# Reordering the first chunk's prologue across ScalarE, TensorE and VectorE so the layer-0 scan starts earlier

A Trainium2 kernel in raw Bass, reviewed for correctness before it was run.

## The reference

~~~python
import numpy as np
import jax
import jax.numpy as jnp
def _softmax(x, axis=-1):
    return jax.nn.softmax(x, axis=axis)
def _gelu(x):
    return jax.nn.gelu(x, approximate=True)
def _silu(x):
    return jax.nn.silu(x)
def _sigmoid(x):
    return jax.nn.sigmoid(x)
def _layernorm(x, axis=-1, eps=1e-05):
    m = jnp.mean(x, axis=axis, keepdims=True)
    v = jnp.var(x, axis=axis, keepdims=True)
    return (x - m) / jnp.sqrt(v + eps)
def _scatter_add(tgt, idx, src, axis=0):
    return tgt.at[idx].add(src)
def _segment_sum(src, seg, n):
    return jax.ops.segment_sum(src, seg, n)
kernel_name = 'mk_adaln_d2_jaxref_r8_339e1a'
def setup_inputs(seed: int=0):
    np.random.seed(seed)
    _w = jnp.asarray
    def _L0_attn_setup():
        import jax, jax.numpy as jnp
        import numpy as np
        B_, L_, DM, DIN, N_, K_, R_ = (1, 128, 128, 256, 16, 4, 64)
        key = jax.random.key(seed)
        ks = jax.random.split(key, 10)
        rn = lambda k, shape, s: jax.random.normal(k, shape, jnp.float32) * s
        dt_min, dt_max = (0.001, 0.1)
        u = jax.random.uniform(ks[6], (DIN,), jnp.float32)
        dt = jnp.exp(u * (np.log(dt_max) - np.log(dt_min)) + np.log(dt_min))
        b_dt = dt + jnp.log(-jnp.expm1(-dt))
        A_log = jnp.log(jnp.broadcast_to(jnp.arange(1, N_ + 1, dtype=jnp.float32), (DIN, N_)))
        return {'x': rn(ks[0], (B_, L_, DM), 1.0), 'W_in': rn(ks[1], (2 * DIN, DM), 0.02), 'conv_w': rn(ks[2], (DIN, K_), 0.1), 'conv_b': rn(ks[3], (DIN,), 0.02), 'W_x': rn(ks[4], (R_ + 2 * N_, DIN), 0.02), 'W_dt': rn(ks[5], (DIN, R_), R_ ** (-0.5)), 'b_dt': b_dt, 'A_log': A_log, 'D_param': jnp.ones((DIN,), jnp.float32), 'W_out': rn(ks[7], (DM, DIN), 0.02)}
    _L0_attn_in = _L0_attn_setup()
    def _L0_ffn_setup():
        import jax, jax.numpy as jnp
        import numpy as np
        B, N, C, F, E, K = (2, 256, 128, 512, 8, 2)
        key = jax.random.key(seed)
        k = jax.random.split(key, 6)
        xavier1 = float(np.sqrt(6.0 / (C + F)))
        xavier2 = float(np.sqrt(6.0 / (F + C)))
        return {'x': jax.random.normal(k[0], (B, N, C), dtype=jnp.float32), 'router_w': jax.random.normal(k[1], (E, C), dtype=jnp.float32) * 0.01, 'w1': jax.random.uniform(k[2], (E, F, C), dtype=jnp.float32, minval=-xavier1, maxval=xavier1), 'b1': jnp.zeros((E, F), dtype=jnp.float32), 'w2': jax.random.uniform(k[3], (E, C, F), dtype=jnp.float32, minval=-xavier2, maxval=xavier2), 'b2': jnp.zeros((E, C), dtype=jnp.float32)}
    _L0_ffn_in = _L0_ffn_setup()
    _L0_c = _w((lambda *s: np.random.randn(*s).astype(np.float32) * 0.05)(2, 128))
    _L0_wmod = _w((lambda *s: np.random.randn(*s).astype(np.float32) * 0.05)(128, 6 * 128) * 128 ** (-0.5))
    def _L1_attn_setup():
        import jax, jax.numpy as jnp
        import numpy as np
        B, L, D, N = (4, 512, 128, 128)
        EPS = 1e-05
        def _gated_scan(A, b):
            def combine(c1, c2):
                a1, u1 = c1
                a2, u2 = c2
                return (a1 * a2, a2 * u1 + u2)
            _, h = jax.lax.associative_scan(combine, (A, b), axis=1)
            return h
        key = jax.random.key(seed)
        ks = jax.random.split(key, 8)
        s = 0.02
        return {'x': jax.random.normal(ks[0], (B, L, D), jnp.float32), 'rms_weight': jnp.ones((D,), jnp.float32), 'w_A': jax.random.normal(ks[1], (D, N), jnp.float32) * s, 'b_A': jnp.zeros((N,), jnp.float32), 'w_x': jax.random.normal(ks[2], (D, N), jnp.float32) * s, 'w_sidegate': jax.random.normal(ks[3], (D, N), jnp.float32) * s, 'w_output': jax.random.normal(ks[4], (D, N), jnp.float32) * s, 'w_o': jax.random.normal(ks[5], (N, D), jnp.float32) * s}
    _L1_attn_in = _L1_attn_setup()
    def _L1_ffn_setup():
        import jax, jax.numpy as jnp
        import numpy as np
        TOPK = 2
        EPS = 1e-06
        key = jax.random.key(seed)
        ks = jax.random.split(key, 8)
        b, t, d, h, n = (2, 128, 128, 256, 16)
        x = jax.random.normal(ks[0], (b, t, d), dtype=jnp.float32)
        router_w = jax.random.normal(ks[1], (n, d), dtype=jnp.float32) * (1.0 / np.sqrt(d))
        router_bias = jnp.zeros((n,), dtype=jnp.float32)
        bank_mag = jax.random.normal(ks[2], (n, d, h), dtype=jnp.float32) * (1.0 / np.sqrt(d))
        bank_freq = jax.random.uniform(ks[3], (n, d, h), dtype=jnp.float32, minval=0.5, maxval=2.0) * (1.0 / np.sqrt(d))
        bank_phase = jax.random.uniform(ks[4], (n, h), dtype=jnp.float32, minval=-0.3, maxval=0.3)
        bank_down = jax.random.normal(ks[5], (n, h, d), dtype=jnp.float32) * (1.0 / np.sqrt(h))
        norm_w = jnp.ones((d,), dtype=jnp.float32)
        return {'x': x, 'router_w': router_w, 'router_bias': router_bias, 'bank_mag': bank_mag, 'bank_freq': bank_freq, 'bank_phase': bank_phase, 'bank_down': bank_down, 'norm_w': norm_w}
    _L1_ffn_in = _L1_ffn_setup()
    _L1_c = _w((lambda *s: np.random.randn(*s).astype(np.float32) * 0.05)(2, 128))
    _L1_wmod = _w((lambda *s: np.random.randn(*s).astype(np.float32) * 0.05)(128, 6 * 128) * 128 ** (-0.5))
    _d = {'L0_attn_x': _L0_attn_in['x'], 'L0_attn_W_in': _L0_attn_in['W_in'], 'L0_attn_conv_w': _L0_attn_in['conv_w'], 'L0_attn_conv_b': _L0_attn_in['conv_b'], 'L0_attn_W_x': _L0_attn_in['W_x'], 'L0_attn_W_dt': _L0_attn_in['W_dt'], 'L0_attn_b_dt': _L0_attn_in['b_dt'], 'L0_attn_A_log': _L0_attn_in['A_log'], 'L0_attn_D_param': _L0_attn_in['D_param'], 'L0_attn_W_out': _L0_attn_in['W_out'], 'L0_ffn_router_w': _L0_ffn_in['router_w'], 'L0_ffn_w1': _L0_ffn_in['w1'], 'L0_ffn_b1': _L0_ffn_in['b1'], 'L0_ffn_w2': _L0_ffn_in['w2'], 'L0_ffn_b2': _L0_ffn_in['b2'], 'L0_c': _L0_c, 'L0_wmod': _L0_wmod, 'L1_attn_rms_weight': _L1_attn_in['rms_weight'], 'L1_attn_w_A': _L1_attn_in['w_A'], 'L1_attn_b_A': _L1_attn_in['b_A'], 'L1_attn_w_x': _L1_attn_in['w_x'], 'L1_attn_w_sidegate': _L1_attn_in['w_sidegate'], 'L1_attn_w_output': _L1_attn_in['w_output'], 'L1_attn_w_o': _L1_attn_in['w_o'], 'L1_ffn_router_w': _L1_ffn_in['router_w'], 'L1_ffn_router_bias': _L1_ffn_in['router_bias'], 'L1_ffn_bank_mag': _L1_ffn_in['bank_mag'], 'L1_ffn_bank_freq': _L1_ffn_in['bank_freq'], 'L1_ffn_bank_phase': _L1_ffn_in['bank_phase'], 'L1_ffn_bank_down': _L1_ffn_in['bank_down'], 'L1_ffn_norm_w': _L1_ffn_in['norm_w'], 'L1_c': _L1_c, 'L1_wmod': _L1_wmod}
    _x0 = _d['L0_attn_x']
    _d['L0_attn_x'] = jax.random.normal(jax.random.fold_in(jax.random.key(seed), 1), (2, 1024, 128), dtype=_x0.dtype)
    del _x0
    return _d
def reference(L0_attn_x, L0_attn_W_in, L0_attn_conv_w, L0_attn_conv_b, L0_attn_W_x, L0_attn_W_dt, L0_attn_b_dt, L0_attn_A_log, L0_attn_D_param, L0_attn_W_out, L0_ffn_router_w, L0_ffn_w1, L0_ffn_b1, L0_ffn_w2, L0_ffn_b2, L0_c, L0_wmod, L1_attn_rms_weight, L1_attn_w_A, L1_attn_b_A, L1_attn_w_x, L1_attn_w_sidegate, L1_attn_w_output, L1_attn_w_o, L1_ffn_router_w, L1_ffn_router_bias, L1_ffn_bank_mag, L1_ffn_bank_freq, L1_ffn_bank_phase, L1_ffn_bank_down, L1_ffn_norm_w, L1_c, L1_wmod):
    def _L0_attn_ref(x, W_in, conv_w, conv_b, W_x, W_dt, b_dt, A_log, D_param, W_out):
        import jax, jax.numpy as jnp
        import numpy as np
        B_, L_, DM, DIN, N_, K_, R_ = (1, 128, 128, 256, 16, 4, 64)
        Din, K = conv_w.shape
        R = W_dt.shape[1]
        N = A_log.shape[1]
        xz = jnp.einsum('bld,ed->ble', x, W_in)
        xs, z = jnp.split(xz, 2, axis=-1)
        xt = jnp.transpose(xs, (0, 2, 1))
        xc = jax.lax.conv_general_dilated(xt, conv_w[:, None, :], (1,), [(K - 1, 0)], feature_group_count=Din)
        xc = jnp.transpose(xc, (0, 2, 1)) + conv_b
        xc = jax.nn.silu(xc)
        x_dbl = jnp.einsum('bld,ed->ble', xc, W_x)
        dt, Bm, Cm = jnp.split(x_dbl, [R, R + N], axis=-1)
        dt = jax.nn.softplus(jnp.einsum('blr,dr->bld', dt, W_dt) + b_dt)
        A = -jnp.exp(A_log)
        A_bar = jnp.exp(dt[..., None] * A)
        Bu = dt[..., None] * Bm[:, :, None, :] * xc[..., None]
        def comb(e1, e2):
            a1, b1 = e1
            a2, b2 = e2
            return (a2 * a1, a2 * b1 + b2)
        _, h_all = jax.lax.associative_scan(comb, (A_bar, Bu), axis=1)
        y = jnp.einsum('bldn,bln->bld', h_all, Cm) + D_param * xc
        y = y * jax.nn.silu(z)
        return jnp.einsum('bld,ed->ble', y, W_out)
    def _L0_ffn_ref(x, router_w, w1, b1, w2, b2):
        import jax, jax.numpy as jnp
        import numpy as np
        B, N, C, F, E, K = (2, 256, 128, 512, 8, 2)
        Bb, Nn, Cc = x.shape
        x_flat = x.reshape(-1, Cc)
        logits = jnp.einsum('tc,ec->te', x_flat, router_w)
        probs = jax.nn.softmax(logits, axis=-1)
        top_w, top_idx = jax.lax.top_k(probs, K)
        top_w = top_w / (jnp.sum(top_w, axis=-1, keepdims=True) + 1e-09)
        h = jnp.einsum('tc,efc->tef', x_flat, w1) + b1[None]
        h = jax.nn.relu(h)
        y = jnp.einsum('tef,ecf->tec', h, w2) + b2[None]
        sel = jnp.take_along_axis(y, top_idx[:, :, None], axis=1)
        out = jnp.einsum('tkc,tk->tc', sel, top_w)
        return out.reshape(Bb, Nn, Cc)
    def _L1_attn_ref(x, rms_weight, w_A, b_A, w_x, w_sidegate, w_output, w_o):
        import jax, jax.numpy as jnp
        import numpy as np
        B, L, D, N = (4, 512, 128, 128)
        EPS = 1e-05
        def _gated_scan(A, b):
            def combine(c1, c2):
                a1, u1 = c1
                a2, u2 = c2
                return (a1 * a2, a2 * u1 + u2)
            _, h = jax.lax.associative_scan(combine, (A, b), axis=1)
            return h
        residual = x
        norm = jnp.sqrt(jnp.mean(x * x, axis=-1, keepdims=True) + EPS)
        xn = x * (rms_weight / norm)
        A = jax.nn.sigmoid(jnp.einsum('bld,dn->bln', xn, w_A) + b_A)
        x_el = jnp.einsum('bld,dn->bln', xn, w_x)
        sidegate = jax.nn.sigmoid(jnp.einsum('bld,dn->bln', xn, w_output))
        gate = jax.nn.sigmoid(jnp.einsum('bld,dn->bln', xn, w_sidegate))
        h = _gated_scan(A, x_el * sidegate)
        y = gate * h
        return jnp.einsum('bln,nd->bld', y, w_o) + residual
    def _L1_ffn_ref(x, router_w, router_bias, bank_mag, bank_freq, bank_phase, bank_down, norm_w):
        import jax, jax.numpy as jnp
        import numpy as np
        TOPK = 2
        EPS = 1e-06
        b, t, d = x.shape
        scores = jnp.einsum('btd,nd->btn', x, router_w) + router_bias
        topv, topi = jax.lax.top_k(scores, TOPK)
        weights = jax.nn.softmax(topv, axis=-1)
        fx = x.reshape(b * t, d)
        mag = jnp.einsum('td,ndh->tnh', fx, bank_mag)
        freq = jnp.einsum('td,ndh->tnh', fx, bank_freq)
        hidden = jnp.tanh(mag) * jnp.cos(jax.nn.softplus(freq) + 0.1 + bank_phase[None, :, :])
        out_all = jnp.einsum('tnh,nhd->tnd', hidden, bank_down)
        ti = topi.reshape(b * t, TOPK)
        sel = jnp.take_along_axis(out_all, ti[:, :, None], axis=1)
        out = jnp.einsum('tkd,tk->td', sel, weights.reshape(b * t, TOPK)).reshape(b, t, d)
        out = out * jax.lax.rsqrt(jnp.mean(out * out, axis=-1, keepdims=True) + EPS) * norm_w
        return out
    x = L0_attn_x
    mod = (_silu(L0_c) @ L0_wmod).reshape(L0_c.shape[0], 6, 1, -1)
    sa, ca, ga, sb, cb, gb = (mod[:, 0], mod[:, 1], mod[:, 2], mod[:, 3], mod[:, 4], mod[:, 5])
    ga = (2 * (ga >= 0) - 1) * jnp.maximum(jnp.abs(ga), 0.25)
    gb = (2 * (gb >= 0) - 1) * jnp.maximum(jnp.abs(gb), 0.25)
    h = _layernorm(x, axis=-1) * (1 + ca) + sa
    x = x + ga * _L0_attn_ref(h, L0_attn_W_in, L0_attn_conv_w, L0_attn_conv_b, L0_attn_W_x, L0_attn_W_dt, L0_attn_b_dt, L0_attn_A_log, L0_attn_D_param, L0_attn_W_out)
    h = _layernorm(x, axis=-1) * (1 + cb) + sb
    x = x + gb * _L0_ffn_ref(h, L0_ffn_router_w, L0_ffn_w1, L0_ffn_b1, L0_ffn_w2, L0_ffn_b2)
    mod = (_silu(L1_c) @ L1_wmod).reshape(L1_c.shape[0], 6, 1, -1)
    sa, ca, ga, sb, cb, gb = (mod[:, 0], mod[:, 1], mod[:, 2], mod[:, 3], mod[:, 4], mod[:, 5])
    ga = (2 * (ga >= 0) - 1) * jnp.maximum(jnp.abs(ga), 0.25)
    gb = (2 * (gb >= 0) - 1) * jnp.maximum(jnp.abs(gb), 0.25)
    h = _layernorm(x, axis=-1) * (1 + ca) + sa
    x = x + ga * _L1_attn_ref(h, L1_attn_rms_weight, L1_attn_w_A, L1_attn_b_A, L1_attn_w_x, L1_attn_w_sidegate, L1_attn_w_output, L1_attn_w_o)
    h = _layernorm(x, axis=-1) * (1 + cb) + sb
    x = x + gb * _L1_ffn_ref(h, L1_ffn_router_w, L1_ffn_router_bias, L1_ffn_bank_mag, L1_ffn_bank_freq, L1_ffn_bank_phase, L1_ffn_bank_down, L1_ffn_norm_w)
    return x
_drawn_inputs = setup_inputs
def setup_inputs(seed=0):
    import zlib
    import numpy as np
    out = dict(_drawn_inputs(seed))
    spreads = {'L0_attn_D_param': (1.0, 0.2),
     'L0_ffn_b1': (0.0, 0.1),
     'L0_ffn_b2': (0.0, 0.1),
     'L1_attn_rms_weight': (1.0, 0.2),
     'L1_attn_b_A': (0.0, 0.1),
     'L1_ffn_router_bias': (0.0, 0.1),
     'L1_ffn_norm_w': (1.0, 0.2)}
    factors = {}
    for name, (base, spread) in spreads.items():
        noise = np.random.default_rng([zlib.crc32(name.encode()), seed]).standard_normal(out[name].shape)
        drawn = base * np.exp(spread * noise) if base else spread * noise
        out[name] = jnp.asarray(drawn.astype(out[name].dtype))
    for name, factor in factors.items():
        out[name] = (out[name] * factor).astype(out[name].dtype)
    return out
~~~

## The kernel before

This version passed the check below.

Parts that the change does not touch are left out, as marked.

~~~python
from contextlib import ExitStack
import concourse.bass as bass
from concourse import mybir
F32 = mybir.dt.float32
BF16 = mybir.dt.bfloat16
I32 = mybir.dt.int32
ALU = mybir.AluOpType
ACT = mybir.ActivationFunctionType
AX = mybir.AxisListType.X
P = 128
BATCH = 2
T = 2048
NTILE = T // P
CHUNK = 512
NCHUNK = T // CHUNK
CT = CHUNK // P
SEQ = T // BATCH
C = 128
DIN = 256
ND = DIN // P
NS = 16
TAPS = 4
PAD = TAPS - 1
R = 64
# ... lines 25 to 31 left out
GT = 4
NG = ST1 // GT
LN_EPS = 1e-5
RMS_EPS1 = 1e-5
RMS_EPS2 = 1e-6
BIG = 64.0
LOWEST = -3.0e38
MAGIC = 1.5 * 2.0 ** 23
TURN = 6.283185
PI = 3.141592653589793
SA, CA, GA, SB, CB, GB = range(6)
TP, C_BANK, Y_BANK = 0, 5, 6
PROJ = ((1, 2, 3, 4), (5, 6, 7, 0))
W0, W1 = 3, 4
STEPS = NCHUNK * NS
BLOAD = 2
# ... lines 48 to 53 left out
V, NVEC = columns([("conv", ND * TAPS), ("convb", ND), ("bdt", ND), ("alog", ND * NS), ("dskip", ND),
                   ("c", 2 * BATCH), ("rmsw", 1), ("ba", 1), ("rw0", E0), ("rw1", E1)])
K, NCONST = columns([("ident", P), ("tri", P), ("sel", NS), ("eiota", E1), ("jiota", ST1),
                     ("reset", E1 * NTILE)])
def adaln_two_layers(nc, x, consts, vecs, w_in, conv_rows, w_x, w_dt, w_out, w1, b1, w2, b2, wmod,
                     w4, wo, mf, phase, down, norm_w, rbias1, out):
    slots_in = [nc.dram_tensor(f"slots_in{l}", (n * P, C), F32, kind="Internal").ap()
                for l, n in enumerate((ST0, ST1))]
    slots_out = [nc.dram_tensor(f"slots_out{l}", (n * P, C), F32, kind="Internal").ap()
                 for l, n in enumerate((ST0, ST1))]
    b_rows = nc.dram_tensor("b_rows", (NCHUNK, NS, CHUNK), F32, kind="Internal").ap()
# ... lines 65 to 67 left out
    with ctx:
# ... lines 69 to 82 left out
        def sem(name):
            return ctx.enter_context(nc.semaphore(name))
# ... lines 85 to 101 left out
        NRT = 9
# ... lines 103 to 201 left out
        ps = ctx.enter_context(nc.psum_tensor("ps", [P, 8, CHUNK], F32))
        def bank(b, n=1):
            return ps[:, b, :] if n == 1 else ps[:, b:b + n, :]
        def chunk_of(buf, c):
            at = PAD + c % 2 * CHUNK
            return buf[:, c // 2, at:at + CHUNK]
# ... lines 208 to 220 left out
        S = {n: sem(n) for n in names}
# ... lines 222 to 224 left out
        YS = (2, GT)
# ... lines 226 to 233 left out
        def _(sp):
            sp.dma_start(vec[:, :], vecs).then_inc(S["in_small"], 16)
            sp.dma_start(cst[:, :], consts).then_inc(S["in_small"], 16)
            for c in range(NCHUNK):
                sp.dma_start(x_tok[:, c * CT:(c + 1) * CT, :], x_rows[:, c * CT:(c + 1) * CT, :]).then_inc(S["in_x"], 16)
            sp.dma_start(wmod_s[:, :, :], wmod).then_inc(S["in_wmod"], 16)
            for dst, src in ((win_s[:, :], w_in), (convr_s[:, :, :], conv_rows.partition_broadcast(P)),
# ... lines 241 to 289 left out
        def _(pool):
# ... lines 291 to 310 left out
            pool.memset(zero_s[:, :], 0.0).then_inc(S["zeros_set"], 1)
            pool.memset(hT[:, :, 0:PAD], 0.0).then_inc(S["pad_zeroed"], 1)
            for g in range(STEPS):
                c, n = divmod(g, NS)
                if n == 0:
                    pool.wait_ge(S["dt_ready"], 2 * c + 2)
# ... lines 317 to 319 left out
                nc.gpsimd.tensor_tensor(bu[:, g % 3, :, :], uT[:, c % 2, :, :],
                                        b_sb[:, g // BLOAD % 2, g % BLOAD, :].unsqueeze(1).broadcast_to([P, ND, CHUNK]),
                                        ALU.mult).then_inc(S["bu_ready"], 1)
            scatter(0)
            save(pool, 0, ST0, ys0)
            gather(0, ST0, y0)
            for c in range(NCHUNK):
                ts = slice(c * CT, (c + 1) * CT)
                pool.wait_ge(S["xn_ready"], c + 1)
                pool.wait_ge(S["rms_sum"], c + 1)
                ga = mod[:, 1, c // 2, GA, :].unsqueeze(1).broadcast_to([P, CT, C])
                nc.gpsimd.tensor_tensor(h_tok[:, ts, :], h_tok[:, ts, :], ga, ALU.mult).then_inc(S["res_ready"], 1)
            scatter(1)
# ... lines 333 to 338 left out
        def _(act):
            chain = [0]
            def then(ins):
                chain[0] += 1
                ins.then_inc(S["act_chain"], 1)
                act.wait_ge(S["act_chain"], chain[0])
            LOG_EXP, SILU_TANH_SIN, SIGMOID = "natural_log_exp_and_others", "silu_and_others", "sigmoid_and_others"
            def rstd(s, c):
                act.wait_ge(S["ln_stats"], s * NCHUNK + c + 1)
                then(nc.scalar.activation(ln_rs[:, c, :], ln_m2[:, c, :], ACT.Ln, bias=vec_eps(LN_EPS), scale=1.0 / C))
                nc.scalar.activation(ln_rs[:, c, :], ln_rs[:, c, :], ACT.Exp, scale=-0.5).then_inc(S["ln_rstd"], 1)
            def vec_eps(v):
                return eps_s[:, {LN_EPS: 0, RMS_EPS2: 1}[v]:{LN_EPS: 0, RMS_EPS2: 1}[v] + 1]
            act.wait_ge(S["in_small"], 32)
            act.wait_ge(S["consts_b"], 5)
            nc.scalar.activation(sc_wide[:, :, :], vec[:, V["c"]].unsqueeze(2).broadcast_to([P, 2 * BATCH, P]), ACT.Silu).then_inc(S["mod_silu"], 1)
            nc.scalar.activation(neg_a[:, :, :], vec[:, V["alog"]].rearrange("p (d n) -> p d n", d=ND), ACT.Exp).then_inc(S["neg_ready"], 1)
            act.preload_act_table_set(LOG_EXP)
            for c in range(NCHUNK):
                rstd(0, c)
            for c in range(NCHUNK):
                b, half = divmod(c, 2)
                act.wait_ge(S["hT_ps"], c + 1)
                act.wait_ge(S["pad_zeroed"], 1)
                nc.scalar.activation(hT[:, b, PAD + half * CHUNK:PAD + (half + 1) * CHUNK], bank(TP), ACT.Copy).then_inc(S["hT_sb"], 1)
            act.wait_ge(S["neg_ready"], 2)
            def z_copy(c):
                if c >= 2:
                    act.wait_ge(S["y_ready"], c - 1)
                for d in range(ND):
                    act.wait_ge(S["z_ps"], 2 * c + d + 1)
                    nc.scalar.activation(zsT[:, c % 2, d, :], bank(W0 + d), ACT.Copy).then_inc(S["z_raw"], 1)
            def silus(c):
                act.preload_act_table_set(SILU_TANH_SIN)
                for d in range(ND):
                    act.wait_ge(S["conv_ps"], 2 * c + d + 1)
                    nc.scalar.activation(xcT[:, c % 2, d, :], bank(W1 - d), ACT.Silu, bias=conv_b[:, d:d + 1]).then_inc(S["xc_ready"], 1)
                act.wait_ge(S["z_raw"], 2 * c + 2)
                for d in range(ND):
                    nc.scalar.activation(zsT[:, c % 2, d, :], zsT[:, c % 2, d, :], ACT.Silu).then_inc(S["zs_ready"], 1)
                act.preload_act_table_set(LOG_EXP)
            def low_and_rows(c):
                act.wait_ge(S["dbl_ps"], c + 1)
                if c:
                    act.wait_ge(S["bc3_ready"], c)
                    act.wait_ge(S["b_rows_saved"], 16 * c)
                nc.scalar.activation(dtlow[:, :], ps[0:R, W1, :], ACT.Copy).then_inc(S["dtlow_sb"], 1)
                nc.scalar.activation(bc_f[:, :], ps[R:R + 2 * NS, W1, :], ACT.Copy).then_inc(S["bcf_ready"], 1)
            def softplus(c, d):
                act.wait_ge(S["dt_ps"], 2 * c + d + 1)
                if c:
# ... lines 390 to 392 left out
                then(nc.scalar.activation(softp[:, d, :], softp[:, d, :], ACT.Exp, scale=-1.0))
                nc.scalar.activation(softp[:, d, :], softp[:, d, :], ACT.Ln, bias=1.0).then_inc(S["softp_done"], 1)
            def decays(g):
                c, n = divmod(g, NS)
                if n == 0:
                    act.wait_ge(S["dt_ready"], 2 * c + 2)
                for d in range(ND):
                    if g >= 2:
                        act.wait_ge(S["scan_done"], 2 * (g - 2) + d + 1)
                    nc.scalar.activation(decay_of(g, d), dtT[:, c % 2, d, :], ACT.Exp,
                                         scale=neg_a[:, d, n:n + 1]).then_inc(S["a_ready"], 1)
            def columns_out(c):
                act.wait_ge(S["hT_ps"], NCHUNK + c + 1)
                if c:
                    act.wait_ge(S["logit_ps"], c)
                nc.scalar.activation(hR[:, :], bank(W0), ACT.Copy).then_inc(S["hT_sb"], 1)
            before = {2: z_copy, 7: silus, 8: low_and_rows, 10: lambda c: softplus(c, 0), 11: lambda c: softplus(c, 1)}
            after = {6: lambda c: rstd(1, c), 12: columns_out}
            for n in sorted(before):
                before[n](0)
            decays(0)
            decays(1)
            for g in range(STEPS):
                c, n = divmod(g, NS)
                if g + 2 < STEPS:
                    decays(g + 2)
                if n in before and c + 1 < NCHUNK:
                    before[n](c + 1)
                if n in after and c:
                    after[n](c - 1)
            for n in sorted(after):
                after[n](NCHUNK - 1)
            act.wait_ge(S["pick_exp"], 1)
            nc.scalar.activation(route[:, 8, 0:E0 * NTILE], route[:, 8, 0:E0 * NTILE], ACT.Exp).then_inc(S["pick_exp_done"], 1)
            act.sem_inc(S["xt_sb0"], 2)
            act.sem_inc(S["ht_sb0"], 2)
            def copy_xt(l, xt, j, u):
                act.wait_ge(S[f"xt_ps{l}"], j + 3)
                nc.scalar.activation(xt[:, u, :], ps[:, u, 0:P], ACT.Copy).then_inc(S[f"xt_sb{l}"], 1)
            def relu_ht(j, u):
                act.wait_ge(S["ht_ps0"], j + 3)
# ... lines 434 to 452 left out
            def columns_in(c):
                act.wait_ge(S["hT_ps"], 2 * NCHUNK + c + 1)
                nc.scalar.activation(chunk_of(hT, c), bank(TP), ACT.Copy).then_inc(S["hT_sb"], 1)
            def sigmoids(c):
                cs = slice(c * CHUNK, (c + 1) * CHUNK)
# ... lines 458 to 464 left out
            def columns_router(c):
                act.wait_ge(S["hT_ps"], 3 * NCHUNK + c + 1)
                nc.scalar.activation(chunk_of(hT, c), bank(PROJ[c % 2][0]), ACT.Copy).then_inc(S["hT_sb"], 1)
            act.preload_act_table_set(LOG_EXP)
            for c in range(NCHUNK + 2):
# ... lines 470 to 476 left out
            act.wait_ge(S["in_phase"], 16)
            nc.scalar.activation(mf_s[:, :, H1:2 * H1], mf_s[:, :, H1:2 * H1], ACT.Copy, scale=1.0 / (2 * PI)).then_inc(S["phase_done"], 1)
            nc.scalar.activation(phase_s[:, :, :], phase_s[:, :, :], ACT.Identity, bias=eps_s[:, 2:3], scale=1.0 / (2 * PI)).then_inc(S["phase_done"], 1)
            act.preload_act_table_set(SIGMOID)
# ... lines 481 to 535 left out
        def _(pe):
            def transposes(s, c, b=TP):
                src = xn_tok if s == 2 else h_tok
                pe.wait_ge(S["xn_ready"] if s == 2 else S["h_ready"], c + 1 if s == 2 else s * NCHUNK + c + 1)
                if s < 3 and (c or s):
                    pe.wait_ge(S["hT_sb"], s * NCHUNK + c)
                for t in range(CT):
                    last = nc.tensor.transpose(ps[:, b, t * P:(t + 1) * P], src[:, c * CT + t, :], ident)
                last.then_inc(S["hT_ps"], 1)
            def logits(l, c, e, b):
                pe.wait_ge(S["hT_sb"], (2 * l + 1) * NCHUNK + c + 1)
                src = hR if l == 0 else chunk_of(hT, c)
                for t in range(CT):
                    last = nc.tensor.matmul(ps[:, b, t * E1:t * E1 + e], src[:, t * P:(t + 1) * P],
                                            vec[:, V[f"rw{l}"]], start=True, stop=True)
                last.then_inc(S["logit_ps"], 1)
            def ranks(l, e):
                pe.wait_ge(S["mask_ready"], l + 1)
                n = e * NTILE
                nc.tensor.matmul(ps[:, 1, 0:n], tri_b[:, :], mask_b[:, 0:n], start=True, stop=True)
                nc.tensor.matmul(ps[:, 2, 0:n], ones_b[:, :], mask_b[:, 0:n], start=True, stop=True).then_inc(S["rank_ps"], 1)
            pe.wait_ge(S["mod_silu"], 1)
            pe.wait_ge(S["in_wmod"], 16)
            pe.wait_ge(S["in_small"], 32)
            for lb, (q0, q1) in enumerate(((1, 2), (3, 4), (5, 6), (7, 0))):
                w = wmod_s[:, lb // BATCH, :]
                nc.tensor.matmul(bank(q0), sc_wide[:, lb, :], w[:, 0:CHUNK], start=True, stop=True)
                nc.tensor.matmul(ps[:, q1, 0:2 * C], sc_wide[:, lb, :], w[:, CHUNK:6 * C], start=True, stop=True).then_inc(S["mod_ps"], 1)
            pe.wait_ge(S["mod_done"], 1)
            for c in range(NCHUNK):
                transposes(0, c)
            pe.wait_ge(S["w_scaled"], 1)
            def z_half(c, d):
                if c:
                    pe.wait_ge(S["softp_done"], 2 * c)
                if c >= 3:
                    pe.wait_ge(S["hT_sb"], NCHUNK + c - 2)
                    pe.wait_ge(S["logit_sb"], c - 2)
                b, lo = c // 2, c % 2 * CHUNK + PAD
                nc.tensor.matmul(bank(W0 + d), win_s[:, DIN + d * P:DIN + (d + 1) * P], hT[:, b, lo:lo + CHUNK],
                                 start=True, stop=True).then_inc(S["z_ps"], 1)
            def conv_taps(c, d, k0):
                pe.wait_ge(S["z_raw"], 2 * c + 2)
                if d == 1 and c >= 2:
                    pe.wait_ge(S["x_added"], c - 1)
                b, lo = c // 2, c % 2 * CHUNK
                for k in range(k0, k0 + TAPS // 2):
                    last = nc.tensor.matmul(bank(W1 - d), wconv[:, k, d * P:(d + 1) * P], hT[:, b, lo + k:lo + k + CHUNK],
                                            start=k == 0, stop=k == TAPS - 1)
                if k == TAPS - 1:
                    last.then_inc(S["conv_ps"], 1)
            def low_rows(c):
                pe.wait_ge(S["xc_ready"], 2 * c + 2)
                for d in range(ND):
                    last = nc.tensor.matmul(ps[0:R + 2 * NS, W1, :], wx_s[:, d, :], xcT[:, c % 2, d, :], start=d == 0, stop=d == ND - 1)
                last.then_inc(S["dbl_ps"], 1)
            def dt_rows(c):
                pe.wait_ge(S["dtlow_sb"], c + 1)
                pe.wait_ge(S["bcf_ready"], c + 1)
                for d in range(ND):
                    nc.tensor.matmul(bank(W0 + d), wdt_s[:, d * P:(d + 1) * P], dtlow[:, :], start=True, stop=True).then_inc(S["dt_ps"], 1)
            def c_row(g):
                c, n = divmod(g, NS)
                if n == 0:
                    pe.wait_ge(S["bc3_ready"], c + 1)
                nc.tensor.matmul(bank(C_BANK if g % 2 else TP), sel_b[:, n, :], bc3[:, c % 2, :], start=True, stop=True).then_inc(S["c_ps"], 1)
            def skip(c, d):
                nc.tensor.matmul(bank(Y_BANK + d), diag_d[:, d, :], xcT[:, c % 2, d, :], start=False, stop=False)
            def project_out(c):
                if c:
                    pe.wait_ge(S["hT_sb"], NCHUNK + c)
                if c + 2 < NCHUNK:
                    pe.wait_ge(S["z_raw"], 2 * (c + 2) + 1)
                pe.wait_ge(S["y_ready"], c + 1)
                for t in range(CT):
                    for d in range(ND):
                        last = nc.tensor.matmul(ps[:, W0, t * P:(t + 1) * P], yT[:, d, t * P:(t + 1) * P],
                                                wout_g[:, c // 2, d, :], start=d == 0, stop=d == ND - 1)
                last.then_inc(S["o_ps"], 1)
            def rows_back(c):
                if c + 2 < NCHUNK:
                    pe.wait_ge(S["softp_done"], 2 * (c + 2) + 1)
                transposes(1, c, W0)
            def score(c):
                if c + 2 < NCHUNK:
                    pe.wait_ge(S["softp_done"], 2 * (c + 2) + 2)
                if c:
                    pe.wait_ge(S["logit_sb"], c)
                logits(0, c, E0, W1)
            before = {0: lambda c: z_half(c, 0), 1: lambda c: z_half(c, 1),
                      3: lambda c: conv_taps(c, 0, 0), 4: lambda c: conv_taps(c, 0, 2),
                      5: lambda c: conv_taps(c, 1, 0), 6: lambda c: conv_taps(c, 1, 2), 8: low_rows, 9: dt_rows}
            after = {2: project_out, 11: rows_back, 13: score}
            for n in sorted(before):
                before[n](0)
            c_row(0)
            c_row(1)
            for g in range(STEPS):
                c, n = divmod(g, NS)
                pe.wait_ge(S["prod_ready"], g + 1)
                if g + 2 < STEPS:
                    c_row(g + 2)
                if n == 0 and c:
                    pe.wait_ge(S["y_ready"], c)
                for d in range(ND):
                    last = nc.tensor.matmul(bank(Y_BANK + d), ident, prod[:, g % 3, d, :], start=n == 0, stop=n == NS - 1)
                last.then_inc(S["sum_done"], 1)
                if n in before and c + 1 < NCHUNK:
                    before[n](c + 1)
                if n in after and c:
                    after[n](c - 1)
                if n in (12, 14):
                    skip(c, n // 14)
            for n in sorted(after):
                after[n](NCHUNK - 1)
            ranks(0, E0)
            def at(j):
                return slice(j, j + 1) if isinstance(j, int) else bass.ds(j, 1)
            def expert_of(l, j, n):
                return pe.value_load(tile_i[0:1, l, at(j)], min_val=0, max_val=n - 1)
            def turn_x(l, xl, j, j2, u):
                pe.wait_ge(loaded[l, u], j2 * 16 + 16)
                nc.tensor.transpose(ps[:, u, 0:P], xl[:, u, :], ident).then_inc(S[f"xt_ps{l}"], 1)
            def up0(j, u):
                e = expert_of(0, j, E0)
# ... lines 661 to 663 left out
            def turn_h0(j, u):
                pe.wait_ge(S["up_sb0"], j + 3)
                for k in range(FK0):
                    last = nc.tensor.transpose(ps[:, 4 + u, k * P:(k + 1) * P], hp0[:, u, k * P:(k + 1) * P], ident)
                last.then_inc(S["ht_ps0"], 1)
            def down_rows(l, j, u, n, fk, ht, w, e_n):
# ... lines 670 to 706 left out
            down0(n - 1, 1)
            pe.wait_ge(S["w_scaled"], 2)
            def project_in(c):
                pe.wait_ge(S["hT_sb"], 2 * NCHUNK + (NCHUNK if c % 2 else c + 1))
                if c >= 2:
                    pe.wait_ge(S["p4_gate"], c - 1)
                    pe.wait_ge(S["x_added"], NCHUNK + c - 1)
                for m, b in enumerate(PROJ[c % 2]):
                    nc.tensor.matmul(bank(b), w4_s[:, m, :], chunk_of(hT, c), start=True, stop=True).then_inc(S["p4_ps"], 1)
            def project_back(c):
                pe.wait_ge(S["gated_y"], c + 1)
# ... lines 718 to 721 left out
            def score_rows(c):
# ... lines 723 to 726 left out
                else:
                    pe.wait_ge(S["hT_sb"], 3 * NCHUNK + c - 1)
                    pe.wait_ge(S["logit_sb"], NCHUNK + c - 1)
                transposes(3, c, a)
# ... lines 731 to 780 left out
        def _(dve):
            chain = [0]
            def then(ins):
                chain[0] += 1
                ins.then_inc(S["dve_chain"], 1)
                dve.wait_ge(S["dve_chain"], chain[0])
            def norm_stats(s, c):
                for t in range(CT):
                    ins = nc.vector.bn_stats(stats[:, t, :], x_tok[:, c * CT + t, :])
# ... lines 790 to 798 left out
                ins.then_inc(S["ln_stats"], 1)
            def norm_scale(s, c):
                l, m = s // 2, (SA, CA) if s % 2 == 0 else (SB, CB)
                dve.wait_ge(S["ln_rstd"], s * NCHUNK + c + 1)
# ... lines 803 to 806 left out
                h = h_tok[:, c * CT:(c + 1) * CT, :]
                wide = lambda k: mod[:, l, c // 2, k, :].unsqueeze(1).broadcast_to([P, CT, C])
                then(nc.vector.tensor_tensor(h, h, wide(m[1]), ALU.mult))
                nc.vector.tensor_tensor(h, h, wide(m[0]), ALU.add).then_inc(S["h_ready"], 1)
                dve.wait_ge(S["h_ready"], s * NCHUNK + c + 1)
            def norm_rows(s, c):
                norm_stats(s, c)
                norm_scale(s, c)
            def take_logits(l, c, e, b):
                dve.wait_ge(S["logit_ps"], l * NCHUNK + c + 1)
                src = ps[:, b, 0:CT * E1].rearrange("p (t e) -> p t e", e=E1)[:, :, 0:e]
                dst = route[:, 0, 0:e * NTILE].rearrange("p (e t) -> p t e", t=NTILE)[:, c * CT:(c + 1) * CT, :]
                if l:
                    ins = nc.vector.tensor_tensor(dst, src, rb1_s[:, :].unsqueeze(1).broadcast_to([P, CT, e]), ALU.add)
                else:
                    ins = nc.vector.tensor_copy(dst, src)
                ins.then_inc(S["logit_sb"], 1)
                dve.wait_ge(S["logit_sb"], l * NCHUNK + c + 1)
            def pick(l, e_n, st):
# ... lines 826 to 830 left out
                def over_e(a):
                    return a.unsqueeze(1).broadcast_to([P, e_n, NTILE])
                iota = cst[:, K["eiota"]][:, 0:e_n].unsqueeze(2).broadcast_to([P, e_n, NTILE])
                for k in range(2):
                    src, best = (0, m12[:, k, :]) if k == 0 else (3, m12[:, k, :])
                    then(nc.vector.tensor_reduce(best, te(src), axis=AX, op=ALU.max))
                    then(nc.vector.tensor_tensor(et(4), et(src), over_e(best), ALU.is_equal))
# ... lines 838 to 844 left out
                if l == 0:
                    nc.vector.tensor_tensor(et(8), et(0), over_e(m12[:, 0, :]), ALU.subtract).then_inc(S["pick_exp"], 1)
                else:
                    nc.vector.tensor_tensor(route[:, 8, 0:NTILE], m12[:, 1, :], m12[:, 0, :], ALU.subtract).then_inc(S["pick_exp"], 1)
                dve.wait_ge(S["rank_ps"], l + 1)
                then(nc.vector.tensor_copy(route[:, 4, 0:n], ps[:, 2, 0:n]))
                then(nc.vector.tensor_tensor_scan(route[:, 5, 0:n], cst[:, K["reset"]][:, 0:n], route[:, 4, 0:n], 0.0, ALU.mult, ALU.add))
                tot = route[:, 5, 0:n].rearrange("p (e t) -> p e t", t=NTILE)[:, :, NTILE - 1]
                then(nc.vector.tensor_scalar(tiles_e[:, 0, 0:e_n], tot, 1.0 / P, 0.5 - 0.5 / P, ALU.mult, ALU.add))
# ... lines 854 to 858 left out
                then(nc.vector.tensor_tensor(route[:, 5, 0:n], route[:, 5, 0:n], ps[:, 1, 0:n], ALU.add))
                then(nc.vector.tensor_tensor(et(5), et(5), tiles_e[:, 3, 0:e_n].unsqueeze(2).broadcast_to([P, e_n, NTILE]), ALU.add))
                for k in range(2):
                    then(nc.vector.tensor_tensor(route[:, 4, 0:n], route[:, 1 + k, 0:n], route[:, 5, 0:n], ALU.mult))
                    then(nc.vector.tensor_reduce(slot_f[:, :], te(4), axis=AX, op=ALU.add))
                    then(nc.vector.tensor_copy(slot_i[:, k, :], slot_f[:, :]))
                cmp = xcmp[0:1, 0:st * e_n].rearrange("p (j e) -> p j e", e=e_n)
                then(nc.vector.tensor_tensor(cmp, cst[0:1, K["jiota"]][:, 0:st].unsqueeze(2).broadcast_to([1, st, e_n]),
                                             tiles_e[0:1, 2, 0:e_n].unsqueeze(1).broadcast_to([1, st, e_n]), ALU.is_ge))
                then(nc.vector.tensor_reduce(tile_f[0:1, 0:st], cmp, axis=AX, op=ALU.add))
                then(nc.vector.tensor_scalar(tile_f[0:1, 0:st], tile_f[0:1, 0:st], float(e_n - 1), None, ALU.min))
# ... lines 870 to 872 left out
                if l == 0:
                    then(nc.vector.tensor_reduce(ssum[:, :], te(8), axis=AX, op=ALU.add))
                    then(nc.vector.reciprocal(wts[:, 0, :], ssum[:, :]))
                    then(nc.vector.tensor_tensor(et(4), et(8), et(2), ALU.mult))
                    then(nc.vector.tensor_reduce(low[:, :], te(4), axis=AX, op=ALU.add))
                    then(nc.vector.tensor_tensor(wts[:, 1, :], low[:, :], wts[:, 0, :], ALU.mult))
                    then(nc.vector.tensor_tensor(low[:, :], wts[:, 0, :], wts[:, 1, :], ALU.add))
                    then(nc.vector.tensor_scalar(low[:, :], low[:, :], 1e-9, None, ALU.add))
                    then(nc.vector.reciprocal(low[:, :], low[:, :]))
                    then(nc.vector.tensor_tensor(wts[:, 0, :], wts[:, 0, :], low[:, :], ALU.mult))
                    then(nc.vector.tensor_tensor(wts[:, 1, :], wts[:, 1, :], low[:, :], ALU.mult))
                else:
                    ex = route[:, 8, 0:NTILE]
                    then(nc.vector.tensor_scalar(low[:, :], ex, 1.0, None, ALU.add))
                    then(nc.vector.reciprocal(wts[:, 0, :], low[:, :]))
                    then(nc.vector.tensor_tensor(wts[:, 1, :], ex, wts[:, 0, :], ALU.mult))
            dve.wait_ge(S["in_small"], 32)
            nc.vector.tensor_copy(tri_b[:, :], cst[:, K["tri"]]).then_inc(S["dve_chain"], 1)
            chain[0] += 1
            for lb, (q0, q1) in enumerate(((1, 2), (3, 4), (5, 6), (7, 0))):
                dve.wait_ge(S["mod_ps"], lb + 1)
                m = mod[:, lb // BATCH, lb % BATCH, :, :].rearrange("p k c -> p (k c)")
                nc.vector.tensor_copy(m[:, 0:CHUNK], bank(q0))
                ins = nc.vector.tensor_copy(m[:, CHUNK:6 * C], ps[:, q1, 0:2 * C])
            ins.then_inc(S["mod_done"], 1)
            dve.wait_ge(S["mod_done"], 1)
            every = mod[:, :, :, :, :].rearrange("p l b k c -> p (l b) k c")
            for k in (CA, CB):
                then(nc.vector.tensor_scalar(every[:, :, k, :], every[:, :, k, :], 1.0, None, ALU.add))
            for c in range(NCHUNK):
                dve.wait_ge(S["in_x"], 16 * (c + 1)) if c else dve.wait_ge(S["in_x"], 16 * NCHUNK)
                norm_rows(0, c)
            dve.wait_ge(S["in_ssm"], 80)
            nc.vector.tensor_tensor(wconv[:, :, :], win_s[:, 0:DIN].unsqueeze(1).broadcast_to([P, TAPS, DIN]), convr_s[:, :, :], ALU.mult)
            for d in range(ND):
                nc.vector.tensor_scalar(diag_d[:, d, :], ident, d_skip[:, d:d + 1], None, ALU.mult)
            nc.vector.tensor_copy(sel_b[:, :, :], cst[0:3 * 2 * NS, K["sel"]].unsqueeze(2).broadcast_to([3 * 2 * NS, NS, P])).then_inc(S["w_scaled"], 1)
            dve.wait_ge(S["neg_ready"], 1)
            nc.vector.tensor_scalar(neg_a[:, :, :], neg_a[:, :, :], -1.0, None, ALU.mult).then_inc(S["neg_ready"], 1)
            for k in (GA, GB):
                g = every[:, :, k, :]
                s0 = prod[:, 0, 0, :].rearrange("p (a c) -> p a c", a=4)
                s1 = prod[:, 0, 1, :].rearrange("p (a c) -> p a c", a=4)
                nc.vector.tensor_scalar(s0, g, 0.0, 2.0, ALU.is_ge, ALU.mult)
                then(nc.vector.scalar_tensor_tensor(out=s1, in0=g, scalar=-1.0, in1=g, op0=ALU.mult, op1=ALU.max))
                nc.vector.tensor_scalar(s0, s0, 1.0, None, ALU.subtract)
                then(nc.vector.tensor_scalar(s1, s1, 0.25, None, ALU.max))
                then(nc.vector.tensor_tensor(g, s0, s1, ALU.mult))
            for b in range(BATCH):
                then(nc.vector.tensor_tensor(wout_g[:, b, :, :], wout_s[:, :, :],
                                             mod[:, 0, b, GA, :].unsqueeze(1).broadcast_to([P, ND, C]), ALU.mult))
            def split_rows(c):
                dve.wait_ge(S["bcf_ready"], c + 1)
                q = c % 2
                then(nc.vector.tensor_copy(bc3[0:2 * NS, q, :], bc_f[:, :]))
                then(nc.vector.tensor_tensor(bc_rest[:, :], bc_f[:, :], bc3[0:2 * NS, q, :], ALU.subtract))
                then(nc.vector.tensor_copy(bc_hi[:, :], bc_rest[:, :]))
                nc.vector.tensor_copy(bc3[2 * NS:4 * NS, q, :], bc_hi[:, :])
                nc.vector.tensor_tensor(bc3[4 * NS:6 * NS, q, :], bc_rest[:, :], bc_hi[:, :], ALU.subtract).then_inc(S["bc3_ready"], 1)
            def dt_and_u(c):
                q = c % 2
                for d in range(ND):
# ... lines 935 to 939 left out
            def scans(g):
                c, n = divmod(g, NS)
                dve.wait_ge(S["bu_ready"], g + 1)
                if g >= 2:
                    dve.wait_ge(S["prod_ready"], g - 1)
                    dve.wait_ge(S["carried"], carries(g - 1))
                for d in range(ND):
                    dve.wait_ge(S["a_ready"], 2 * g + d + 1)
                    nc.vector.tensor_tensor_scan(hs[:, g % 2, d, :], decay_of(g, d), bu[:, g % 3, d, :],
                                                 carry[:, d, n:n + 1] if c % 2 else 0.0,
                                                 ALU.mult, ALU.add).then_inc(S["scan_done"], 1)
            def products(g):
                c, n = divmod(g, NS)
                dve.wait_ge(S["scan_done"], 2 * g + 2)
                dve.wait_ge(S["c_ps"], g + 1)
                if g >= 3:
                    dve.wait_ge(S["sum_done"], g - 2)
                nc.vector.tensor_tensor(prod[:, g % 3, :, :], hs[:, g % 2, :, :],
                                        bank(C_BANK if g % 2 else TP).unsqueeze(1).broadcast_to([P, ND, CHUNK]),
                                        ALU.mult).then_inc(S["prod_ready"], 1)
                if c % 2 == 0:
                    nc.vector.tensor_copy(carry[:, :, n:n + 1], hs[:, g % 2, :, CHUNK - 1:CHUNK]).then_inc(S["carried"], 1)
            def gate_y(c):
                dve.wait_ge(S["sum_done"], (c + 1) * NS)
                dve.wait_ge(S["zs_ready"], 2 * c + 2)
                if c == 0:
                    dve.wait_ge(S["zeroed"], 16 * (-(-ST0 // 6) + -(-ST1 // 6)))
                else:
                    dve.wait_ge(S["o_ps"], c)
                nc.vector.tensor_tensor(yT[:, :, :], bank(Y_BANK, 2), zsT[:, c % 2, :, :], ALU.mult).then_inc(S["y_ready"], 1)
            def add_x(c):
                dve.wait_ge(S["o_ps"], c + 1)
                xs = x_tok[:, c * CT:(c + 1) * CT, :]
                nc.vector.tensor_tensor(xs, xs, bank(W0).rearrange("p (t c) -> p t c", c=C), ALU.add).then_inc(S["x_added"], 1)
                dve.wait_ge(S["x_added"], c + 1)
                norm_stats(1, c)
            before = {11: split_rows, 13: dt_and_u}
            after = {1: gate_y, 5: add_x, 7: lambda c: norm_scale(1, c), 15: lambda c: take_logits(0, c, E0, W1)}
            for n in sorted(before):
                before[n](0)
            for g in range(STEPS):
                c, n = divmod(g, NS)
                scans(g)
                if g:
                    products(g - 1)
                if n in before and c + 1 < NCHUNK:
                    before[n](c + 1)
                if n in after and c:
                    after[n](c - 1)
            products(STEPS - 1)
            for n in sorted(after):
                after[n](NCHUNK - 1)
            pick(0, E0, ST0)
            dve.wait_ge(S["in_w1"], 64)
            dve.sem_inc(S["up_sb0"], 2)
            dve.sem_inc(S["dn_sb0"], 2)
            def at(j):
                return slice(j, j + 1) if isinstance(j, int) else bass.ds(j, 1)
            def expert_of(l, j, n):
                return dve.value_load(tile_i[0:1, l, at(j)], min_val=0, max_val=n - 1)
# ... lines 1000 to 1031 left out
            def experts_in(c):
                ts = slice(c * CT, (c + 1) * CT)
                then(weigh(c, 0, y0, y0[0]))
                then(nc.vector.tensor_tensor(y0[0][:, ts, :], y0[0][:, ts, :], mod[:, 0, c // 2, GB, :].unsqueeze(1).broadcast_to([P, CT, C]), ALU.mult))
                then(nc.vector.tensor_tensor(x_tok[:, ts, :], x_tok[:, ts, :], y0[0][:, ts, :], ALU.add))
                norm_stats(2, c)
            def rms_scale(c):
                dve.wait_ge(S["rms_sum"], c + 1)
# ... lines 1040 to 1042 left out
            def gated_scan(c):
# ... lines 1044 to 1047 left out
                dve.wait_ge(S["p4_a"], c + 1)
                then(nc.vector.tensor_tensor_scan(scanT[:, cs], aT[:, cs], bT[:, cs], scanT[:, c * CHUNK - 1:c * CHUNK] if c % 2 else 0.0,
                                                  ALU.mult, ALU.add))
                dve.wait_ge(S["p4_gate"], c + 1)
                nc.vector.tensor_tensor(gateT[:, cs], gateT[:, cs], scanT[:, cs], ALU.mult).then_inc(S["gated_y"], 1)
            def attention_in(c):
# ... lines 1054 to 1058 left out
                dve.wait_ge(S["x_added"], NCHUNK + c + 1)
                norm_stats(3, c)
            for c in range(NCHUNK + 2):
                if c < NCHUNK:
# ... lines 1063 to 1065 left out
                if c == 1:
                    dve.wait_ge(S["in_l1"], 32)
                    then(nc.vector.tensor_scalar(w4_s[:, :, :], w4_s[:, :, :], vec[:, V["rmsw"]], None, ALU.mult))
                    nc.vector.tensor_tensor(wo_g[:, :, :], mod[:, 1, :, GA, :], wo_s[:, :].unsqueeze(1).broadcast_to([P, BATCH, C]),
                                            ALU.mult).then_inc(S["w_scaled"], 1)
                if c > 1:
                    rms_scale(c - 2)
# ... lines 1073 to 1174 left out
def kernel(**inputs):
# ... lines 1176 to 1220 left out
    for name, a in arrays.items():
        a = np.ascontiguousarray(a)
        ins[f"in_{name}"] = a
        aps.append(nc.dram_tensor(f"in_{name}", a.shape, _mybir.dt.from_np(a.dtype), kind="ExternalInput").ap())
    out = nc.dram_tensor("out_0", (T, C), F32, kind="ExternalOutput").ap()
# ... lines 1226 to 1229 left out
~~~

## The change

The change shortens the lead-in to the layer-0 scan loop. Instead of normalising, transposing and copying all four chunks before any projection starts, it pushes chunk 0 through z, convolution, low-rank and dt projections. The transposes, copies and scalings of chunks 1 to 3 are interleaved into that path. Constant preparation (`diag_d`, `sel_b`, `neg_a`) and the layer-norm statistics move ahead of the modulation results, and each remaining wait is placed at the step that uses the data.

~~~diff
--- before.py
+++ after.py
@@ -355,14 +355,12 @@
             nc.scalar.activation(neg_a[:, :, :], vec[:, V["alog"]].rearrange("p (d n) -> p d n", d=ND), ACT.Exp).then_inc(S["neg_ready"], 1)
             act.preload_act_table_set(LOG_EXP)
             for c in range(NCHUNK):
                 rstd(0, c)
-            for c in range(NCHUNK):
-                b, half = divmod(c, 2)
+            def columns_first(c):
                 act.wait_ge(S["hT_ps"], c + 1)
                 act.wait_ge(S["pad_zeroed"], 1)
-                nc.scalar.activation(hT[:, b, PAD + half * CHUNK:PAD + (half + 1) * CHUNK], bank(TP), ACT.Copy).then_inc(S["hT_sb"], 1)
-            act.wait_ge(S["neg_ready"], 2)
+                nc.scalar.activation(chunk_of(hT, c), bank(TP), ACT.Copy).then_inc(S["hT_sb"], 1)
             def z_copy(c):
                 if c >= 2:
                     act.wait_ge(S["y_ready"], c - 1)
                 for d in range(ND):
@@ -407,10 +405,18 @@
                     act.wait_ge(S["logit_ps"], c)
                 nc.scalar.activation(hR[:, :], bank(W0), ACT.Copy).then_inc(S["hT_sb"], 1)
             before = {2: z_copy, 7: silus, 8: low_and_rows, 10: lambda c: softplus(c, 0), 11: lambda c: softplus(c, 1)}
             after = {6: lambda c: rstd(1, c), 12: columns_out}
-            for n in sorted(before):
-                before[n](0)
+            columns_first(0)
+            z_copy(0)
+            silus(0)
+            columns_first(1)
+            low_and_rows(0)
+            columns_first(2)
+            softplus(0, 0)
+            softplus(0, 1)
+            columns_first(3)
+            act.wait_ge(S["neg_ready"], 2)
             decays(0)
             decays(1)
             for g in range(STEPS):
                 c, n = divmod(g, NS)
@@ -561,12 +567,10 @@
                 w = wmod_s[:, lb // BATCH, :]
                 nc.tensor.matmul(bank(q0), sc_wide[:, lb, :], w[:, 0:CHUNK], start=True, stop=True)
                 nc.tensor.matmul(ps[:, q1, 0:2 * C], sc_wide[:, lb, :], w[:, CHUNK:6 * C], start=True, stop=True).then_inc(S["mod_ps"], 1)
             pe.wait_ge(S["mod_done"], 1)
-            for c in range(NCHUNK):
-                transposes(0, c)
-            pe.wait_ge(S["w_scaled"], 1)
             def z_half(c, d):
+                pe.wait_ge(S["hT_sb"], c + 1)
                 if c:
                     pe.wait_ge(S["softp_done"], 2 * c)
                 if c >= 3:
                     pe.wait_ge(S["hT_sb"], NCHUNK + c - 2)
@@ -577,8 +581,9 @@
             def conv_taps(c, d, k0):
                 pe.wait_ge(S["z_raw"], 2 * c + 2)
                 if d == 1 and c >= 2:
                     pe.wait_ge(S["x_added"], c - 1)
+                pe.wait_ge(S["w_scaled"], 1)
                 b, lo = c // 2, c % 2 * CHUNK
                 for k in range(k0, k0 + TAPS // 2):
                     last = nc.tensor.matmul(bank(W1 - d), wconv[:, k, d * P:(d + 1) * P], hT[:, b, lo + k:lo + k + CHUNK],
                                             start=k == 0, stop=k == TAPS - 1)
@@ -625,10 +630,17 @@
             before = {0: lambda c: z_half(c, 0), 1: lambda c: z_half(c, 1),
                       3: lambda c: conv_taps(c, 0, 0), 4: lambda c: conv_taps(c, 0, 2),
                       5: lambda c: conv_taps(c, 1, 0), 6: lambda c: conv_taps(c, 1, 2), 8: low_rows, 9: dt_rows}
             after = {2: project_out, 11: rows_back, 13: score}
-            for n in sorted(before):
+            transposes(0, 0)
+            for n in (0, 1, 3, 4, 5, 6):
                 before[n](0)
+            transposes(0, 1)
+            low_rows(0)
+            transposes(0, 2)
+            dt_rows(0)
+            transposes(0, 3)
+            pe.wait_ge(S["hT_sb"], NCHUNK)
             c_row(0)
             c_row(1)
             for g in range(STEPS):
                 c, n = divmod(g, NS)
@@ -888,8 +900,16 @@
                     then(nc.vector.tensor_tensor(wts[:, 1, :], ex, wts[:, 0, :], ALU.mult))
             dve.wait_ge(S["in_small"], 32)
             nc.vector.tensor_copy(tri_b[:, :], cst[:, K["tri"]]).then_inc(S["dve_chain"], 1)
             chain[0] += 1
+            for d in range(ND):
+                nc.vector.tensor_scalar(diag_d[:, d, :], ident, d_skip[:, d:d + 1], None, ALU.mult)
+            nc.vector.tensor_copy(sel_b[:, :, :], cst[0:3 * 2 * NS, K["sel"]].unsqueeze(2).broadcast_to([3 * 2 * NS, NS, P]))
+            dve.wait_ge(S["neg_ready"], 1)
+            nc.vector.tensor_scalar(neg_a[:, :, :], neg_a[:, :, :], -1.0, None, ALU.mult).then_inc(S["neg_ready"], 1)
+            for c in range(NCHUNK):
+                dve.wait_ge(S["in_x"], 16 * NCHUNK)
+                norm_stats(0, c)
             for lb, (q0, q1) in enumerate(((1, 2), (3, 4), (5, 6), (7, 0))):
                 dve.wait_ge(S["mod_ps"], lb + 1)
                 m = mod[:, lb // BATCH, lb % BATCH, :, :].rearrange("p k c -> p (k c)")
                 nc.vector.tensor_copy(m[:, 0:CHUNK], bank(q0))
@@ -898,18 +918,14 @@
             dve.wait_ge(S["mod_done"], 1)
             every = mod[:, :, :, :, :].rearrange("p l b k c -> p (l b) k c")
             for k in (CA, CB):
                 then(nc.vector.tensor_scalar(every[:, :, k, :], every[:, :, k, :], 1.0, None, ALU.add))
-            for c in range(NCHUNK):
-                dve.wait_ge(S["in_x"], 16 * (c + 1)) if c else dve.wait_ge(S["in_x"], 16 * NCHUNK)
-                norm_rows(0, c)
+            norm_scale(0, 0)
             dve.wait_ge(S["in_ssm"], 80)
-            nc.vector.tensor_tensor(wconv[:, :, :], win_s[:, 0:DIN].unsqueeze(1).broadcast_to([P, TAPS, DIN]), convr_s[:, :, :], ALU.mult)
-            for d in range(ND):
-                nc.vector.tensor_scalar(diag_d[:, d, :], ident, d_skip[:, d:d + 1], None, ALU.mult)
-            nc.vector.tensor_copy(sel_b[:, :, :], cst[0:3 * 2 * NS, K["sel"]].unsqueeze(2).broadcast_to([3 * 2 * NS, NS, P])).then_inc(S["w_scaled"], 1)
-            dve.wait_ge(S["neg_ready"], 1)
-            nc.vector.tensor_scalar(neg_a[:, :, :], neg_a[:, :, :], -1.0, None, ALU.mult).then_inc(S["neg_ready"], 1)
+            nc.vector.tensor_tensor(wconv[:, :, :], win_s[:, 0:DIN].unsqueeze(1).broadcast_to([P, TAPS, DIN]), convr_s[:, :, :],
+                                    ALU.mult).then_inc(S["w_scaled"], 1)
+            norm_scale(0, 1)
+            norm_scale(0, 2)
             for k in (GA, GB):
                 g = every[:, :, k, :]
                 s0 = prod[:, 0, 0, :].rearrange("p (a c) -> p a c", a=4)
                 s1 = prod[:, 0, 1, :].rearrange("p (a c) -> p a c", a=4)
@@ -974,10 +990,11 @@
                 dve.wait_ge(S["x_added"], c + 1)
                 norm_stats(1, c)
             before = {11: split_rows, 13: dt_and_u}
             after = {1: gate_y, 5: add_x, 7: lambda c: norm_scale(1, c), 15: lambda c: take_logits(0, c, E0, W1)}
-            for n in sorted(before):
-                before[n](0)
+            split_rows(0)
+            norm_scale(0, 3)
+            dt_and_u(0)
             for g in range(STEPS):
                 c, n = divmod(g, NS)
                 scans(g)
                 if g:
~~~

## The check

The check is the build for the chip, then a run in the instruction-level simulator with its race detector on. The run must end, and the outputs must be finite and agree with the reference within bounds. The ways it can end:

A. it passes
B. a data race: two accesses to the same memory (SBUF, PSUM or DRAM) that nothing orders, a PSUM bank conflict among them
C. a semaphore race: a wait that different increments can meet, or an increment or clear that is not ordered with a wait and can change what the wait sees
D. deadlock or hang: instructions wait on each other for ever, whether the build finds the cycle, the simulator stops, or the run times out
E. NaN or inf turns up in an output or on the way
F. wrong values: finite, but they differ from the reference by more than the check allows
G. a read of memory that was never written or still holds another tile's data, or an access out of bounds
H. the build refuses the kernel: no space, an operand or instruction that the hardware rules do not allow, or a check of the builder such as low-precision accumulation
I. the chip stops the program with an error

## The review, before the run

**Weights by DMA (riskiest).** `win_s` is loaded by SP in the loop that starts `((win_s[:, :], w_in), (convr_s...`. VectorE waits for that group with `dve.wait_ge(S["in_ssm"], 80)`, five transfers of 16. TensorE never waits on `in_ssm` itself. Before the change it had `pe.wait_ge(S["w_scaled"], 1)` ahead of every projection, and `w_scaled` was raised after VectorE's `in_ssm` wait. That one wait covered `wconv` and also the raw `win_s` read by `z_half`.

The wait now sits in `conv_taps`, which comes after `z_half(0, 0)` and `z_half(0, 1)`. The chain behind the first `z_half` is:
- `pe.wait_ge(S["hT_sb"], 1)`, raised by ScalarE's `columns_first(0)`
- `hT_ps` 1, raised by `transposes(0, 0)`
- `h_ready` 1, raised by VectorE's `norm_scale(0, 0)`

VectorE issues `norm_scale(0, 0)` before `dve.wait_ge(S["in_ssm"], 80)`. The other TensorE waits are `mod_silu`, `in_wmod`, `in_small` and `mod_done`, and none includes `in_ssm`. ScalarE adds `ln_stats`, `consts_b` and `pad_zeroed`, none of which shows a path from `in_ssm` either.

`in_wmod` belongs to an earlier SP transfer. The Trainium skill's DMA page says that issue order does not order completions; only the transfer's own full semaphore count does. So the matmul reading `win_s[:, DIN + d * P:...]` for chunk 0 is unordered with the DMA write of `win_s`.

In time, the 256 KB load probably lands during the modulation matmuls, so the values would likely be right. A detector that follows ordering still sees a write and a read with nothing between them.

**Other in_ssm weights.** `wx_s` and `wdt_s` are read after `conv_taps(0, ...)` has waited for `w_scaled`. `wconv` is covered by the same wait. `wout_s` is read on VectorE after its own wait. Safe.

**Constants moved early.** `diag_d` and `sel_b` read `vec` and `cst` after `in_small` 32. They precede `wconv` on VectorE, so `w_scaled` covers them for TensorE. `neg_ready` goes to 1 by ScalarE, then to 2 by VectorE, and ScalarE waits for 2 before `decays(0)`. Safe.

**hT and bank TP.** `hT_sb` counts 1 to 4 in chunk order. `transposes(0, c)` waits for `hT_sb` ≥ c before overwriting bank 0. `pe.wait_ge(S["hT_sb"], NCHUNK)` keeps `c_row(0)` off bank 0 until the last copy. `chunk_of(hT, c)` gives the same columns as before. The chunk 0 convolution reads columns 0 to 514; chunk 1 is written from 515. Safe.

**Banks 3 and 4.** Convolution waits for `z_raw` 2, `low_rows` for `xc_ready` 2, and `dt_rows` for `dtlow_sb` 1 and `bcf_ready` 1. Every reuse follows ScalarE's read.

**Deadlock.** ScalarE copies chunk 1 before `low_and_rows(0)`, matching TensorE's T1, `low_rows`, T2. It copies chunk 2 before `softplus`, matching T2, `dt_rows`, T3. VectorE's `norm_scale(0, 3)` follows `split_rows(0)`, which needs only `bcf_ready` 1, already reachable. `dt_and_u(0)` needs `softp_done`, which does not depend on T3. No cycle.

**Statistics.** Four `norm_stats(0, c)` now run back to back and reuse `stats`. `ln_m2` and `ln_rs` are indexed by chunk. The hidden middle presumably chains its operations and keeps a mean per chunk. If its last operation reads `stats`, the next `bn_stats` overwrites it with no wait in between. This is a second, weaker suspicion of the same kind.

**Numerics and shapes.** The arithmetic is unchanged, `GA` and `GB` are still clamped before use, and the activation table sets still match.

Least trusted place: `z_half(0, d)` reading `win_s`. The repair is a TensorE wait on `in_ssm` 80 before the first `z_half`.

Chances: A 9%, B 81%, C 2%, D 2%, E 1%, F 2%, G 2%, H 0.5%, I 0.5%.

Forecast: B

## The result

The version failed with a data race.

~~~text
RaceCondition: Single-core race (core 0)
READ(win_s_101) without proper synchronization with prior op WRITE(win_s_101) that updates in_ssm to 16, but this READ only waited on in_ssm >= 0. The prior op is SDMA packets on HWDGE queue of SP (qSPDynamicHW) engines 0,1,2,3,4,5,6,7,8,9,10,11,12,13,14,15 (#7 on engine 0).
Prior Instruction I-156 :  SP DMACopy out=[dt.float32@win_s_101_set:[[512, 128], [1, 512]]] in=[dt.float32@in_w_in_set:[[512, 128], [1, 512]]] queue=qSPDynamicHW mode=Copy oob_is_err=True cce_op=AluOpType.bypass single_packet=False ant_dge_precooked=True  update:S[in_ssm]+=16
Current Instruction I-1940 :  PE Matmult wait:S[hT_sb]>=1 out=[dt.float32@ps_set+1536:[[4096, 128], [1, 512]]] in=[dt.float32@hT_51_set+3:[[2054, 128], [1, 512]], dt.float32@win_s_101_set+256:[[512, 128], [1, 128]]] start_tensor_calc=True stop_tensor_calc=True tile_size=(128, 128) tile_position=(0, 0)  update:S[z_ps]++1
~~~

## The repair

A later version passed the same check. Against the failing version:

~~~diff
--- before.py
+++ after.py
@@ -626,18 +626,19 @@
                     pe.wait_ge(S["softp_done"], 2 * (c + 2) + 2)
                 if c:
                     pe.wait_ge(S["logit_sb"], c)
                 logits(0, c, E0, W1)
             before = {0: lambda c: z_half(c, 0), 1: lambda c: z_half(c, 1),
                       3: lambda c: conv_taps(c, 0, 0), 4: lambda c: conv_taps(c, 0, 2),
                       5: lambda c: conv_taps(c, 1, 0), 6: lambda c: conv_taps(c, 1, 2), 8: low_rows, 9: dt_rows}
             after = {2: project_out, 11: rows_back, 13: score}
             transposes(0, 0)
+            pe.wait_ge(S["in_ssm"], 80)
             for n in (0, 1, 3, 4, 5, 6):
                 before[n](0)
             transposes(0, 1)
             low_rows(0)
             transposes(0, 2)
             dt_rows(0)
             transposes(0, 3)
             pe.wait_ge(S["hT_sb"], NCHUNK)
             c_row(0)
~~~

## Why

**The cause.** `z_half` uses `win_s[:, DIN + d * P:DIN + (d + 1) * P]` as matmul weights. SP loads `win_s` by DMA, and the tool shows that transfer updating `in_ssm` by 16. Before the repair, no printed TensorE wait names `in_ssm`. In the passing version it inherited the ordering from VectorE:

1. VectorE ran `dve.wait_ge(S["in_ssm"], 80)`.
2. It then built `wconv`, `diag_d` and `sel_b`, and the last of these raised `w_scaled`.
3. TensorE ran `pe.wait_ge(S["w_scaled"], 1)` after its four `transposes` calls and before any `z_half`.

That wait therefore guarded two things: the derived tensors that VectorE wrote, and the raw DMA data behind them.

The change moved it into `conv_taps`, just ahead of the use of `wconv`. The new prologue `for n in (0, 1, 3, 4, 5, 6)` runs `z_half(0, 0)` and `z_half(0, 1)` first. For chunk 0 the only wait inside `z_half` is the new `pe.wait_ge(S["hT_sb"], c + 1)`. Behind `hT_sb` 1 stand `hT_ps` 1 and `h_ready` 1, and VectorE reaches `h_ready` 1 in `norm_scale(0, 0)`, which stands before its `in_ssm` wait in both versions. No path from the DMA is left.

**The message identifies the trip.**
- `wait:S[hT_sb]>=1` is `c + 1` with c = 0.
- The output offset 1536 is 3 × 512, bank 3, which is `W0 + d` with d = 0.
- The weight offset 256 is `DIN`, and the `hT` offset 3 is `PAD`.

So the read is `z_half(0, 0)`. The prior write takes `in_ssm` to 16, the first of the five 16s in 80, and the read had "only waited on in_ssm >= 0". `z_half(0, 1)` was exposed in the same way. From `conv_taps(0, 0, 0)` onwards TensorE has passed `w_scaled`, so later chunks were covered.

**The repair.** One line is added: `pe.wait_ge(S["in_ssm"], 80)` after `transposes(0, 0)` and before the first `z_half`. It waits for the completion of the transfers that write the data, so it cures the fault and does not merely quiet the detector. The count 80 matters. By that count five transfers of 16 share the semaphore, and the Trainium skill's DMA page says that with several in flight on one semaphore a partial count can be filled by early completions of a later one. Only 80 shows that `win_s` has landed.

The `w_scaled` wait in `conv_taps` stays and is still needed, since VectorE writes `wconv`. The early `diag_d`, `sel_b` and `neg_a`, the back-to-back `norm_stats(0, c)` and the interleaved transposes are unchanged by the repair and passed with it.

**Not settled.** The run does not show whether the simulator's values for chunk 0 were wrong, because the detector stopped it first. Placing the `in_ssm` wait earlier or later within the unguarded stretch was not run.

## On a chip

Yes, it could: if the matmul started before the `win_s` transfer had landed, chunk 0's z projection would use whatever SBUF held, which could give wrong numbers, and nothing in the code would report it. This rests on the code, which leaves no wait, and on the Trainium skill's DMA page, which makes the full completion count the only evidence that data has landed. Whether the timing would expose it is not run; `win_s` was issued only just after transfers that TensorE does wait for, so the window may be narrow.

## The review in hindsight

The review was right. The deciding step was to ask what the moved wait had covered besides the tensor it is named for: "That one wait covered `wconv` and also the raw `win_s` read by `z_half`." It then followed `hT_sb` back through `hT_ps` and `h_ready` to `norm_scale(0, 0)`, and noted that this stands before VectorE's `in_ssm` wait. It named the same matmul as the tool and the same repair.

Two smaller remarks hold less well. That the load "probably lands during the modulation matmuls" is a guess about timing that no run shows. The second suspicion, the reuse of `stats` by consecutive `norm_stats` calls, did not materialise: the repair leaves that order alone and the check passed.

## What to carry to other kernels

When a wait is moved closer to the use it is named for, list everything the old position guarded, including data that reached the engine only through another engine's earlier wait. For each DMA-loaded operand, trace from its first reader on each engine back to the DMA's own semaphore; a chain that ends at an earlier transfer's semaphore, as at `in_wmod` here, does not order it. Where several transfers in flight together share one semaphore, wait for their full total.
